# A change to a kernel

A Trainium2 kernel in Tile for eight cores. Each change is traced through the code before it is run; then its result is given, and at the end why.

## The inputs

From the reference program:

~~~python
kernel_name = 'mk_prb_d1_jaxref_r8_6bd542'
~~~

The reference program's inputs, by name, type and shape, before any split over the cores:

~~~text
L0_attn_x: bfloat16 [8, 512, 128]
L0_attn_delta: bfloat16 [128, 2, 1]
L0_attn_alpha: bfloat16 [128, 2, 1]
L0_attn_beta: bfloat16 [128, 2, 1]
L0_attn_gamma: bfloat16 [128, 2]
L0_attn_omega: bfloat16 [128]
L0_ffn_Wg: bfloat16 [4, 128, 4]
L0_ffn_bg: bfloat16 [4, 4]
L0_ffn_W1: bfloat16 [4, 128, 512]
L0_ffn_b1: bfloat16 [4, 512]
L0_ffn_W2: bfloat16 [4, 512, 128]
L0_ffn_b2: bfloat16 [4, 128]
~~~

## The kernel

This version passes the check below.

~~~python
from contextlib import ExitStack
import concourse.bass as bass
from concourse import mybir
from concourse.kernels.custom_comms.operand import get_peer_info
from concourse.libnrt import ArmIdentity
from concourse.masks import make_identity
BF = mybir.dt.bfloat16
F32 = mybir.dt.float32
ALU = mybir.AluOpType
ACTF = mybir.ActivationFunctionType
ENG = mybir.EngineType
P = 128
C = 4
E = 4
J = 4
R = 4
ORDER = (1, 2, 3, 0)
LASTE = ORDER[-1]
ARMS = 128
def input_shard_spec():
    return {"L0_attn_x": (("core_a", "core_b", "hbm"), None, None)}
def rank0_of(arm):
    base = arm.logical - arm.logical % 8
    for k in range(ARMS):
        a = ArmIdentity(k, n=ARMS)
        if a.logical == base:
            return a.pa
    raise AssertionError
def kernel(tc, ins, outs):
    nc = tc.nc
    out = outs[0]
    with ExitStack() as ctx:
        const = ctx.enter_context(tc.sbuf_pool(name="const", bufs=1))
        work = ctx.enter_context(tc.sbuf_pool(name="work", bufs=2))
        hpool = ctx.enter_context(tc.sbuf_pool(name="hpool", bufs=6))
        ps_h = ctx.enter_context(tc.psum_pool(name="ps_h", bufs=4))
        ps_y = ctx.enter_context(tc.psum_pool(name="ps_y", bufs=2))
        ps_c = ctx.enter_context(tc.psum_pool(name="ps_c", bufs=1))
        ps_m = ctx.enter_context(tc.psum_pool(name="ps_m", bufs=1))
        x_sb = const.tile([P, C, P], BF, name="x_sb")
        xin = ins["L0_attn_x"][0].rearrange("(p c) d -> p c d", c=C)
        w1 = const.tile([P, E, 512], BF, name="w1")
        w2 = const.tile([P, E, J, P], BF, name="w2")
        prm = const.tile([P, 9], BF, name="prm")
        b1 = const.tile([P, E, J], BF, name="b1")
        wg = const.tile([P, R, E], BF, name="wg")
        bgb = const.tile([P, R, E], BF, name="bgb")
        b2r = const.tile([P, P], BF, name="b2r")
        bd = const.tile([P, C, P], BF, name="bd")
        ident = const.tile([P, P], BF, name="ident")
        every = [const.tile([P, 7, 256], BF, name=f"every{h}") for h in range(2)]
        def load_w(e):
            nc.sync.dma_start(w1[:, e, :], ins["L0_ffn_W1"][e])
            nc.sync.dma_start(w2[:, e], ins["L0_ffn_W2"][e].rearrange("(p j) h -> p j h", j=J))
        nc.sync.dma_start(x_sb[:, 0:2, :], xin[:, 0:2, :])
        nc.sync.dma_start(x_sb[:, 2:4, :], xin[:, 2:4, :])
        load_w(ORDER[0])
        nc.sync.dma_start(b1[:], ins["L0_ffn_b1"].rearrange("e (p j) -> p e j", j=J))
        nc.sync.dma_start(wg[:], ins["L0_ffn_Wg"].rearrange("r h e -> h r e"))
        nc.sync.dma_start(bgb[:].rearrange("p r e -> p (r e)"), ins["L0_ffn_bg"].rearrange("(o r) e -> o (r e)", o=1).to_broadcast([P, R * E]))
        nc.sync.dma_start(prm[:, 0:2], ins["L0_attn_delta"].rearrange("d n o -> d (n o)"))
        nc.sync.dma_start(prm[:, 2:4], ins["L0_attn_alpha"].rearrange("d n o -> d (n o)"))
        load_w(ORDER[1])
        nc.sync.dma_start(prm[:, 4:6], ins["L0_attn_beta"].rearrange("d n o -> d (n o)"))
        nc.sync.dma_start(prm[:, 6:8], ins["L0_attn_gamma"][:, :])
        nc.sync.dma_start(prm[:, 8:9], ins["L0_attn_omega"].rearrange("(d o) -> d o", o=1))
        warm = const.tile([P, P], BF, name="warm")
        nc.vector.memset(warm[:], 0.0)
        eps = const.tile([P, 1], F32, name="eps")
        nc.vector.memset(eps[:], 1e-5)
        nc.vector.memset(b2r[:], 0.0)
        make_identity(nc, ident[:])
        nc.vector.memset(every[0][:], 0.0)
        nc.gpsimd.memset(every[1][:], 0.0)
        nc.gpsimd.memset(bd[:], 0.0)
        sel = const.tile([P, P], BF, name="sel")
        nc.gpsimd.memset(sel[:], 0.0)
        for g in range(4):
            nc.gpsimd.memset(sel[32 * g : 32 * g + 1, :], 1.0)
        cwpad = const.tile([P, C, 32], BF, name="cwpad")
        nc.gpsimd.memset(cwpad[:], 0.0)
        for g in range(4):
            nc.sync.dma_start(b2r[32 * g : 32 * g + E, :], ins["L0_ffn_b2"][:, :])
        load_w(ORDER[2])
        load_w(ORDER[3])
        cc = ctx.enter_context(tc.collective(replica_groups=[list(range(8))], shared_outs=[every[0][:], every[1][:]], sems=2))
        b1f = const.tile([P, E, J], F32, name="b1f")
        curbank = ps_c.tile([P, 512], F32, name="curbank")
        curps = [curbank[:, h * 256 : h * 256 + 256] for h in range(2)]
        base = const.tile([P, C, P], F32, name="base")
        xn = const.tile([P, C, P], BF, name="xn")
        q = const.tile([P, 2], F32, name="q")
        cf = const.tile([P, 3], F32, name="cf")
        diag = const.tile([P, 3, P], BF, name="diag")
        sc = const.tile([P, 2, 512], BF, name="sc")
        xt = const.tile([P, P, C], BF, name="xt")
        xt2 = xt[:].rearrange("h p c -> h (p c)")
        ms = tc.manual_schedule(engines={ENG.PE, ENG.Activation, ENG.DVE})
        ctx.enter_context(ms)
        wps = ps_m.tile([P, 4, P], F32, name="wps", tag="m")
        for i in range(9):
            nc.tensor.matmul(wps[:], warm[:], warm[:].rearrange("p (o m) -> p o m", o=1).to_broadcast([P, 4, P]), start=(i == 0), stop=(i == 8), skip_group_check=True)
        gdum = work.tile([P, 1], F32, name="gdum")
        nc.scalar.activation(gdum[:], eps[:], ACTF.Sqrt)
        st = work.tile([P, C, 6], F32, name="st")
        mv = work.tile([P, C, 2], F32, name="mv")
        rstd = work.tile([P, C], F32, name="rstd")
        for half in range(2):
            cs = (2 * half, 2 * half + 1)
            for c in cs:
                nc.vector.bn_stats(st[:, c, :], x_sb[:, c, :])
            for c in cs:
                nc.vector.bn_aggr(mv[:, c, :], st[:, c, :])
            nc.scalar.activation(rstd[:, cs[0] : cs[0] + 2], mv[:, cs[0] : cs[0] + 2, 1], ACTF.Sqrt, bias=eps[:])
        for half in range(2):
            cs = (2 * half, 2 * half + 1)
            nc.vector.reciprocal(rstd[:, cs[0] : cs[0] + 2], rstd[:, cs[0] : cs[0] + 2])
            for c in cs:
                nc.vector.tensor_scalar(xn[:, c, :], x_sb[:, c, :], mv[:, c, 0:1], rstd[:, c : c + 1], ALU.subtract, ALU.mult)
        nc.scalar.activation(gdum[:], eps[:], ACTF.Gelu_apprx_tanh)
        curT = None
        def new_cur():
            nonlocal curT
            curT = work.tile([P, 512], BF, name="curT")
        def tr(src_c, half, first=False):
            for i in range(2):
                nc.tensor.matmul(curps[half][:, i * P : (i + 1) * P], src_c(2 * half + i), ident[:], start=(first and half == 0 and i == 0), stop=True, skip_group_check=True)
        def copy_cur(half):
            nc.vector.tensor_copy(curT[:, half * 256 : half * 256 + 256], curps[half])
        new_cur()
        for half in range(2):
            tr(lambda c: xn[:, c, :], half, first=True)
            copy_cur(half)
            if half == 0:
                nc.vector.tensor_copy(b1f[:], b1[:])
        units = []
        for e in ORDER:
            if e in (ORDER[0], LASTE):
                for half in range(2):
                    for j in range(J):
                        units.append((e, j, half))
            else:
                for j in range(J):
                    units.append((e, j, None))
        NU = len(units)
        all_units = [(r,) + u for r in range(R) for u in units]
        hps = {}
        cur_of = {}
        ytile = {}
        cwt = {}
        def span(half):
            return (0, 512) if half is None else (half * 256, half * 256 + 256)
        def emit_w1(k):
            r, e, j, half = all_units[k]
            a, b = span(half)
            t = ps_h.tile([P, 512], F32, name="h_ps")
            nc.tensor.matmul(t[:, 0 : b - a], w1[:, e, j::J], curT[:, a:b], start=True, stop=True)
            hps[k] = t
        hmt = {}
        cwb = {}
        def emit_act(k):
            r, e, j, half = all_units[k]
            a, b = span(half)
            hm = hpool.tile([P, 512], BF, name="hm")
            nc.scalar.activation(hm[:, 0 : b - a], hps.pop(k)[:, 0 : b - a], ACTF.Gelu_apprx_tanh, bias=b1f[:, e, j : j + 1])
            hmt[k] = hm
        def emit_scale(k):
            r, e, j, half = all_units[k]
            sm = hpool.tile([P, 256], BF, name="sm")
            (nc.gpsimd if j < 2 else nc.vector).tensor_tensor(sm[:], hmt[k][:, 0:256], cwb[r][:, half * 256 : half * 256 + 256], ALU.mult)
            hmt[k] = sm
        def emit_w2(k):
            r, e, j, half = all_units[k]
            hm = hmt.pop(k)
            if e == LASTE and r < R - 1:
                nc.tensor.matmul(curps[half], w2[:, e, j, :], hm[:], start=False, stop=True, skip_group_check=True)
                return
            key = (r, e, half if e == LASTE else None)
            first = key not in ytile
            if first:
                ytile[key] = ps_y.tile([P, C, P], F32, name="y_ps")
            y = ytile[key]
            a, b = span(half)
            cs = range(a // P, b // P)
            for c in cs:
                yc = c - (2 * half if e == LASTE else 0)
                nc.tensor.matmul(y[:, yc, :], hm[:, c * P - a : c * P - a + P], w2[:, e, j, :], start=(first and c == cs[0]), stop=(j == J - 1), skip_group_check=True)
        lgps = {}
        def emit_logits(r, half):
            if half == 0:
                lgps[r] = ps_m.tile([P, C, E], F32, name="lg_ps", tag="m")
            for c in (2 * half, 2 * half + 1):
                nc.tensor.matmul(lgps[r][:, c, :], curT[:, c * P : (c + 1) * P], wg[:, r, :], start=(c == 0), stop=True, skip_group_check=True)
        gate = {}
        def emit_gate1(r):
            lg = work.tile([P, C, E], F32, name="lg")
            nc.vector.tensor_tensor(lg[:], lgps[r][:], bgb[:, r : r + 1, :].to_broadcast([P, C, E]), ALU.add)
            hi = work.tile([P, C, 2], F32, name="hi")
            lo = work.tile([P, C, 2], F32, name="lo")
            nc.vector.tensor_tensor(hi[:], lg[:, :, 0:2], lg[:, :, 2:4], ALU.max)
            nc.vector.tensor_tensor(lo[:], lg[:, :, 0:2], lg[:, :, 2:4], ALU.min)
            m = work.tile([P, C, 4], F32, name="m")
            nc.vector.tensor_tensor(m[:, :, 0], hi[:, :, 0], hi[:, :, 1], ALU.max)
            nc.vector.tensor_tensor(m[:, :, 1], hi[:, :, 0], hi[:, :, 1], ALU.min)
            nc.vector.tensor_tensor(m[:, :, 2], lo[:, :, 0], lo[:, :, 1], ALU.max)
            nc.vector.tensor_tensor(m[:, :, 1], m[:, :, 1], m[:, :, 2], ALU.max)
            nc.vector.tensor_tensor(m[:, :, 2], m[:, :, 0], m[:, :, 1], ALU.add)
            d = work.tile([P, C, E], F32, name="d")
            nc.vector.scalar_tensor_tensor(d[:], lg[:], 2.0, m[:, :, 2:3].to_broadcast([P, C, E]), ALU.mult, ALU.subtract)
            msk = work.tile([P, C, E], F32, name="msk")
            nc.vector.tensor_tensor(msk[:], lg[:], m[:, :, 1:2].to_broadcast([P, C, E]), ALU.is_ge)
            gate[r] = (d, msk)
        def emit_gate_act(r):
            d, msk = gate[r]
            t = work.tile([P, C, E], F32, name="t")
            nc.scalar.activation(t[:], d[:], ACTF.Tanh, scale=0.5)
            gate[r] = (t, msk)
        def emit_gate2(r):
            t, msk = gate[r]
            nc.vector.tensor_scalar(t[:], t[:], 0.5, 0.5, ALU.mult, ALU.add)
            cw = work.tile([P, C, E], F32, name="cw")
            nc.vector.tensor_tensor(cw[:], t[:], msk[:], ALU.mult)
            nc.vector.tensor_copy(cwpad[:, :, 0:E], cw[:])
            gate[r] = cw
        def emit_bd():
            ct = work.tile([P, C, 32], BF, name="ct")
            nc.vector.transpose(ct[:], cwpad[:])
            for g in range(4):
                gs = slice(32 * g, 32 * g + 32)
                nc.gpsimd.tensor_copy(bd[gs, :, gs], ct[gs, :, :])
        def emit_b2(half):
            nc.tensor.matmul(curps[half], b2r[:], bd[:, 2 * half : 2 * half + 2, :], start=False, stop=True, skip_group_check=True)
        def emit_cwb(r):
            t = ps_m.tile([P, 512], F32, name="cb_ps", tag="m")
            nc.tensor.matmul(t[:], sel[:], bd[:].rearrange("p c n -> p (c n)"), start=True, stop=True)
            s_ = work.tile([P, 512], BF, name="cwb")
            nc.vector.tensor_copy(s_[:], t[:])
            cwb[r] = s_
        bz = {}
        def emit_curtok(c):
            if c == 0:
                bz[0] = ps_m.tile([P, C, P], F32, name="bz", tag="m")
            nc.tensor.matmul(bz[0][:, c, :], curT[:, c * P : (c + 1) * P], ident[:], start=(c == 0), stop=False, skip_group_check=True)
        def emit_bz():
            for c in range(C):
                nc.tensor.matmul(bz[0][:, c, :], bd[:, c, :], b2r[:], start=False, stop=True, skip_group_check=True)
        prod = {}
        def emit_prod(r, e):
            y = ytile[(r, e, None)]
            pr = work.tile([P, C, P], BF, name=f"pr{e}")
            nc.vector.tensor_tensor(pr[:], y[:], gate[r][:, :, e : e + 1].to_broadcast([P, C, P]), ALU.mult)
            prod[(r, e)] = pr
        def emit_sum(r, c):
            e = ORDER[2]
            if c == 0:
                prod[(r, "t")] = work.tile([P, C, P], BF, name="s012")
            nc.vector.scalar_tensor_tensor(prod[(r, "t")][:, c, :], ytile[(r, e, None)][:, c, :], gate[r][:, c, e : e + 1], S01[r][:, c, :], ALU.mult, ALU.add)
        def emit_add(r, a, b, name):
            s = work.tile([P, C, P], BF, name=name)
            nc.vector.tensor_tensor(s[:], a[:], b[:], ALU.add)
            return s
        S01 = {}
        zt = {}
        def attn_params():
            th = work.tile([P, 4], F32, name="th")
            nc.scalar.activation(th[:], prm[:, 0:4], ACTF.Tanh, scale=0.5)
            sg = work.tile([P, 4], F32, name="sg")
            nc.gpsimd.tensor_scalar(sg[:], th[:], 0.5, 0.5, ALU.mult, ALU.add)
            nc.gpsimd.tensor_tensor(q[:], sg[:, 0:2], sg[:, 2:4], ALU.mult)
            nc.gpsimd.tensor_scalar(q[:], q[:], -1.0, 1.0, ALU.mult, ALU.add)
            nc.gpsimd.tensor_tensor(cf[:, 0:2], sg[:, 0:2], prm[:, 4:6], ALU.mult)
            nc.gpsimd.tensor_tensor(cf[:, 0:2], cf[:, 0:2], prm[:, 6:8], ALU.mult)
            nc.gpsimd.tensor_scalar(cf[:, 0:2], cf[:, 0:2], 0.5 * (0.5**0.5), None, ALU.mult)
            nc.gpsimd.tensor_scalar(cf[:, 2:3], prm[:, 8:9], 0.5, None, ALU.mult)
            for n in range(3):
                nc.gpsimd.tensor_scalar(diag[:, n, :], ident[:], cf[:, n : n + 1], None, ALU.mult)
        def attn_scan(n):
            nc.vector.tensor_tensor_scan(sc[:, n, :], q[:, n : n + 1].to_broadcast([P, 512]), xt2, 0.0, ALU.mult, ALU.add)
        def attn_pe(c):
            if c == 0:
                zt["z"] = ps_m.tile([P, C, P], F32, name="z_ps", tag="m")
            for n in range(3):
                src = xt2 if n == 2 else sc[:, n, :]
                nc.tensor.matmul(zt["z"][:, c, :], src[:, c::C], diag[:, n, :], start=(c == 0 and n == 0), stop=(n == 2), skip_group_check=True)
        def attn_act():
            tz = work.tile([P, C, P], F32, name="tz")
            nc.scalar.activation(tz[:], zt["z"][:], ACTF.Tanh)
            zt["t"] = tz
        def attn_dve():
            tz = zt["t"]
            nc.vector.scalar_tensor_tensor(tz[:], tz[:], 1.0, zt["z"][:], ALU.add, ALU.mult)
            nc.gpsimd.tensor_tensor(base[:], x_sb[:], tz[:], ALU.add)
        res = [const.tile([P, 2, P], BF, name=f"res{h}") for h in range(2)]
        def final_half(half):
            y = ytile[(R - 1, LASTE, half)]
            cw = gate[R - 1]
            for i in range(2):
                c = 2 * half + i
                nc.vector.scalar_tensor_tensor(res[half][:, i, :], y[:, i, :], cw[:, c, LASTE : LASTE + 1], base[:, c, :], ALU.mult, ALU.add)
        LA = 4
        emit_w1(0)
        nc.gpsimd.tensor_copy(xt[:, :, 0:2], curT[:, 0:256].rearrange("h (c p) -> h p c", c=2))
        emit_w1(1)
        emit_logits(0, 0)
        emit_w1(2)
        emit_w1(3)
        emit_logits(0, 1)
        nc.gpsimd.tensor_copy(xt[:, :, 2:4], curT[:, 256:512].rearrange("h (c p) -> h p c", c=2))
        emit_gate1(0)
        NT = len(all_units)
        for k in range(NT):
            r, e, j, half = all_units[k]
            i = k % NU
            last = r == R - 1
            emit_act(k)
            if r == 0 and i == 1:
                attn_params()
            if i == 8:
                emit_gate_act(r)
                emit_gate2(r)
            if r == 2 and i == 11:
                attn_act()
                attn_dve()
            if last or i < 16:
                emit_w2(k)
                if k + LA < NT:
                    emit_w1(k + LA)
            else:
                if i == 16:
                    emit_sum(r, 0)
                    emit_sum(r, 1)
                emit_scale(k)
                if i == 20:
                    new_cur()
                    emit_sum(r, 2)
                    copy_cur(0)
                    emit_sum(r, 3)
                emit_w1(k + LA)
                if i in (17, 21):
                    emit_b2(i // 21)
                if i in (18, 22):
                    s012 = prod[(r, "t")]
                    tr(lambda c: s012[:, c, :], i // 22)
                if i == 18:
                    emit_w2(k - 2)
                if i == 19:
                    for kk in range(k - 2, k + 1):
                        emit_w2(kk)
                if i == 23:
                    emit_logits(r + 1, 0)
                if i >= 20:
                    emit_w2(k)
                if i == 23:
                    copy_cur(1)
            if i == 0 and r > 0:
                emit_logits(r, 1)
                emit_gate1(r)
            if r == 2 and 4 <= i <= 7:
                attn_pe(i - 4)
            if last and 3 <= i <= 6:
                emit_curtok(i - 3)
            if r == 0 and i == 5:
                attn_scan(0)
            if r == 1 and i == 5:
                attn_scan(1)
            if i == 9:
                emit_bd()
                emit_prod(r, ORDER[0])
            if i == 11:
                emit_prod(r, ORDER[1])
                S01[r] = emit_add(r, prod[(r, ORDER[0])], prod[(r, ORDER[1])], "s01")
            if last:
                if i == 12:
                    emit_bz()
                    nc.vector.tensor_tensor(base[:], base[:], bz[0][:], ALU.add)
                    nc.vector.tensor_tensor(base[:], base[:], S01[r][:], ALU.add)
                if i == 15:
                    emit_prod(r, ORDER[2])
                    nc.vector.tensor_tensor(base[:], base[:], prod[(r, ORDER[2])][:], ALU.add)
                if i in (19, 23):
                    final_half(i // 23)
                continue
            if i == 11:
                emit_cwb(r)
        for arm in tc.SwitchCoreId([ENG.Pool], n=ARMS):
            rank = arm.logical % 8
            root = rank0_of(arm)
            if rank == 0:
                cc.wait_entry_barrier(synchronizes=[])
                for h in range(2):
                    cc.wait_inc(cc.sems[h], sum(bin(m).count("1") for m in masks_to(arm)), acquire=[every[h][:]])
            else:
                info = get_peer_info(arm.pa, root)
                for h in range(2):
                    cc.remote_dma(every[h][:, rank - 1, :], res[h][:].rearrange("p c h -> p (c h)"), remote_sem=cc.sems[h], pid=info.peer_pid, routing_id=info.peer_routing_id, dma_engine_mask=info.peer_dma_mask)
        outv = out.rearrange("b (p c) d -> p b (c d)", c=C)
        for h in range(2):
            cols = slice(h * 256, h * 256 + 256)
            nc.scalar.dma_start(outv[:, 0, cols], res[h][:].rearrange("p c h -> p (c h)"))
            nc.sync.dma_start(outv[:, 1:8, cols], every[h][:])
def masks_to(root_arm):
    res = []
    for k in range(ARMS):
        a = ArmIdentity(k, n=ARMS)
        if a.logical // 8 == root_arm.logical // 8 and a.logical % 8:
            res.append(get_peer_info(a.pa, root_arm.pa).peer_dma_mask)
    assert len(res) == 7
    return res
~~~

## The check

Each version is built for the chip and then run in the instruction-level simulator with its race detector on. The run must end, and the outputs must be finite and agree with the reference within bounds. A version can fail by a data race, a semaphore race, a deadlock, NaN or inf, wrong values, a read of memory that it has not written, or a refusal by the build. The simulator fills memory that was never written with NaN and refuses most reads of bytes that still belong to an earlier tile. Tile gives a tile its slot at its first write; tiles of one tag take their slots in the order in which the code first writes them, while other ready work may be reordered; a deadlock over slots is found when the kernel is built.

## Change 1, to the kernel above

~~~diff
--- before.py
+++ after.py
@@ -36,7 +36,6 @@
         ps_h = ctx.enter_context(tc.psum_pool(name="ps_h", bufs=4))
         ps_y = ctx.enter_context(tc.psum_pool(name="ps_y", bufs=2))
         ps_c = ctx.enter_context(tc.psum_pool(name="ps_c", bufs=1))
-        ps_m = ctx.enter_context(tc.psum_pool(name="ps_m", bufs=1))
         x_sb = const.tile([P, C, P], BF, name="x_sb")
         xin = ins["L0_attn_x"][0].rearrange("(p c) d -> p c d", c=C)
         w1 = const.tile([P, E, 512], BF, name="w1")
@@ -85,8 +84,8 @@
         load_w(ORDER[3])
         cc = ctx.enter_context(tc.collective(replica_groups=[list(range(8))], shared_outs=[every[0][:], every[1][:]], sems=2))
         b1f = const.tile([P, E, J], F32, name="b1f")
-        curbank = ps_c.tile([P, 512], F32, name="curbank")
-        curps = [curbank[:, h * 256 : h * 256 + 256] for h in range(2)]
+        curt = [ps_c.tile([P, 256], F32, name=f"curps{h}") for h in range(2)]
+        curps = [t[:] for t in curt]
         base = const.tile([P, C, P], F32, name="base")
         xn = const.tile([P, C, P], BF, name="xn")
         q = const.tile([P, 2], F32, name="q")
@@ -97,7 +96,7 @@
         xt2 = xt[:].rearrange("h p c -> h (p c)")
         ms = tc.manual_schedule(engines={ENG.PE, ENG.Activation, ENG.DVE})
         ctx.enter_context(ms)
-        wps = ps_m.tile([P, 4, P], F32, name="wps", tag="m")
+        wps = ps_y.tile([P, 4, P], F32, name="wps", tag="y")
         for i in range(9):
             nc.tensor.matmul(wps[:], warm[:], warm[:].rearrange("p (o m) -> p o m", o=1).to_broadcast([P, 4, P]), start=(i == 0), stop=(i == 8), skip_group_check=True)
         gdum = work.tile([P, 1], F32, name="gdum")
@@ -124,7 +123,7 @@
             curT = work.tile([P, 512], BF, name="curT")
         def tr(src_c, half, first=False):
             for i in range(2):
-                nc.tensor.matmul(curps[half][:, i * P : (i + 1) * P], src_c(2 * half + i), ident[:], start=(first and half == 0 and i == 0), stop=True, skip_group_check=True)
+                nc.tensor.matmul(curps[half][:, i * P : (i + 1) * P], src_c(2 * half + i), ident[:], start=(first and i == 0), stop=True, skip_group_check=True)
         def copy_cur(half):
             nc.vector.tensor_copy(curT[:, half * 256 : half * 256 + 256], curps[half])
         new_cur()
@@ -153,7 +152,7 @@
         def emit_w1(k):
             r, e, j, half = all_units[k]
             a, b = span(half)
-            t = ps_h.tile([P, 512], F32, name="h_ps")
+            t = ps_h.tile([P, 512], F32, name="h_ps", tag="h")
             nc.tensor.matmul(t[:, 0 : b - a], w1[:, e, j::J], curT[:, a:b], start=True, stop=True)
             hps[k] = t
         hmt = {}
@@ -167,7 +166,7 @@
         def emit_scale(k):
             r, e, j, half = all_units[k]
             sm = hpool.tile([P, 256], BF, name="sm")
-            (nc.gpsimd if j < 2 else nc.vector).tensor_tensor(sm[:], hmt[k][:, 0:256], cwb[r][:, half * 256 : half * 256 + 256], ALU.mult)
+            (nc.gpsimd if j == 0 else nc.vector).tensor_tensor(sm[:], hmt[k][:, 0:256], cwb[r][:, half * 256 : half * 256 + 256], ALU.mult)
             hmt[k] = sm
         def emit_w2(k):
             r, e, j, half = all_units[k]
@@ -178,7 +177,7 @@
             key = (r, e, half if e == LASTE else None)
             first = key not in ytile
             if first:
-                ytile[key] = ps_y.tile([P, C, P], F32, name="y_ps")
+                ytile[key] = ps_y.tile([P, C, P], F32, name="y_ps", tag="y")
             y = ytile[key]
             a, b = span(half)
             cs = range(a // P, b // P)
@@ -188,7 +187,7 @@
         lgps = {}
         def emit_logits(r, half):
             if half == 0:
-                lgps[r] = ps_m.tile([P, C, E], F32, name="lg_ps", tag="m")
+                lgps[r] = ps_y.tile([P, C, E], F32, name="lg_ps", tag="y")
             for c in (2 * half, 2 * half + 1):
                 nc.tensor.matmul(lgps[r][:, c, :], curT[:, c * P : (c + 1) * P], wg[:, r, :], start=(c == 0), stop=True, skip_group_check=True)
         gate = {}
@@ -231,7 +230,7 @@
         def emit_b2(half):
             nc.tensor.matmul(curps[half], b2r[:], bd[:, 2 * half : 2 * half + 2, :], start=False, stop=True, skip_group_check=True)
         def emit_cwb(r):
-            t = ps_m.tile([P, 512], F32, name="cb_ps", tag="m")
+            t = ps_y.tile([P, 512], F32, name="cb_ps", tag="y")
             nc.tensor.matmul(t[:], sel[:], bd[:].rearrange("p c n -> p (c n)"), start=True, stop=True)
             s_ = work.tile([P, 512], BF, name="cwb")
             nc.vector.tensor_copy(s_[:], t[:])
@@ -239,7 +238,7 @@
         bz = {}
         def emit_curtok(c):
             if c == 0:
-                bz[0] = ps_m.tile([P, C, P], F32, name="bz", tag="m")
+                bz[0] = ps_h.tile([P, C, P], F32, name="bz", tag="h")
             nc.tensor.matmul(bz[0][:, c, :], curT[:, c * P : (c + 1) * P], ident[:], start=(c == 0), stop=False, skip_group_check=True)
         def emit_bz():
             for c in range(C):
@@ -278,7 +277,7 @@
             nc.vector.tensor_tensor_scan(sc[:, n, :], q[:, n : n + 1].to_broadcast([P, 512]), xt2, 0.0, ALU.mult, ALU.add)
         def attn_pe(c):
             if c == 0:
-                zt["z"] = ps_m.tile([P, C, P], F32, name="z_ps", tag="m")
+                zt["z"] = ps_h.tile([P, C, P], F32, name="z_ps", tag="h")
             for n in range(3):
                 src = xt2 if n == 2 else sc[:, n, :]
                 nc.tensor.matmul(zt["z"][:, c, :], src[:, c::C], diag[:, n, :], start=(c == 0 and n == 0), stop=(n == 2), skip_group_check=True)
@@ -318,7 +317,7 @@
             if i == 8:
                 emit_gate_act(r)
                 emit_gate2(r)
-            if r == 2 and i == 11:
+            if r == 2 and i == 13:
                 attn_act()
                 attn_dve()
             if last or i < 16:
@@ -330,35 +329,43 @@
                     emit_sum(r, 0)
                     emit_sum(r, 1)
                 emit_scale(k)
-                if i == 20:
+                if i < 20:
+                    emit_w1(k + LA)
+                if i == 19:
+                    emit_sum(r, 2)
+                    emit_sum(r, 3)
                     new_cur()
-                    emit_sum(r, 2)
-                    copy_cur(0)
-                    emit_sum(r, 3)
-                emit_w1(k + LA)
-                if i in (17, 21):
-                    emit_b2(i // 21)
-                if i in (18, 22):
+                if i == 17:
+                    emit_b2(0)
+                    emit_b2(1)
+                if i == 18:
                     s012 = prod[(r, "t")]
-                    tr(lambda c: s012[:, c, :], i // 22)
-                if i == 18:
+                    tr(lambda c: s012[:, c, :], 0)
                     emit_w2(k - 2)
                 if i == 19:
                     for kk in range(k - 2, k + 1):
                         emit_w2(kk)
-                if i == 23:
-                    emit_logits(r + 1, 0)
-                if i >= 20:
+                    copy_cur(0)
+                if i == 20:
+                    emit_w2(k)
+                    emit_w1(k + LA)
+                    tr(lambda c: s012[:, c, :], 1)
+                if i == 21:
+                    emit_w2(k)
+                    emit_w1(k + LA)
+                if i >= 22:
                     emit_w2(k)
                 if i == 23:
                     copy_cur(1)
+                    emit_w1(k + LA - 1)
+                    emit_w1(k + LA)
+                    emit_logits(r + 1, 0)
             if i == 0 and r > 0:
                 emit_logits(r, 1)
                 emit_gate1(r)
-            if r == 2 and 4 <= i <= 7:
-                attn_pe(i - 4)
-            if last and 3 <= i <= 6:
-                emit_curtok(i - 3)
+            if r == 2 and i == 10:
+                for c in range(C):
+                    attn_pe(c)
             if r == 0 and i == 5:
                 attn_scan(0)
             if r == 1 and i == 5:
@@ -371,6 +378,8 @@
                 S01[r] = emit_add(r, prod[(r, ORDER[0])], prod[(r, ORDER[1])], "s01")
             if last:
                 if i == 12:
+                    for c in range(C):
+                        emit_curtok(c)
                     emit_bz()
                     nc.vector.tensor_tensor(base[:], base[:], bz[0][:], ALU.add)
                     nc.vector.tensor_tensor(base[:], base[:], S01[r][:], ALU.add)
@@ -380,7 +389,7 @@
                 if i in (19, 23):
                     final_half(i // 23)
                 continue
-            if i == 11:
+            if i == 13:
                 emit_cwb(r)
         for arm in tc.SwitchCoreId([ENG.Pool], n=ARMS):
             rank = arm.logical % 8
~~~

### Trace

1. The hunks, in order.
 - `ps_m` is removed, which frees one PSUM bank.
 - `curbank` (one bank, two halves) becomes `curps0` and `curps1`, two `[P, 256]` F32 tiles in `ps_c`.
 - `wps`, `lg_ps` and `cb_ps` move to `ps_y` tag "y" (2 slots), shared with `y_ps`. `bz` and `z_ps` move to `ps_h` tag "h" (4 slots), shared with `h_ps`.
 - `tr` sets `start=(first and i == 0)` for each half.
 - `emit_scale` uses Pool only for `j == 0`.
 - `attn_act`/`attn_dve` move from i=11 to i=13; `attn_pe` becomes one burst at i=10.
 - The tail i=16..23 is reordered: sums, `new_cur`, copies, `emit_b2`, `tr` and the lookahead `emit_w1`.
 - `emit_curtok` moves to i=12, and `emit_cwb` from i=11 to i=13.

2. PSUM banks. `ps_h` takes 4 and `ps_y` 2. The two `ps_c` tiles have different names, as `every0`/`every1` do in a bufs=1 pool and both stay live. Each 1 KiB tile pads to a bank, so `ps_c` takes 2. The total is 4+2+2 = 8, exactly the chip's eight.

3. Do the written-bits of `curps` survive the split? The Trainium skill (PSUM) says a `first_mm` clears the bits of its whole bank. With two banks, each half needs its own start: `tr` at i=0 of each half clears its bank and writes columns 0-127, then i=1 finds clear bits and overwrites 128-255. Later `emit_b2`, `tr` and `emit_w2` use `start=False` and add. The old single start would have left bank 1 uncleared; the new condition supplies it.

4. Tag "y", first-write order in round 0: `wps`, `lg0`, y1, y2, y3, `cb`, `lg1`. `wps` has no reader and is done after nine matmuls.
 - y1 (i=0) takes the `wps` slot.
 - y2 (i=8) needs `lg0` read: `emit_gate1(0)` stands before the loop.
 - y3 (i=12) needs y1 read: `emit_prod(r, ORDER[0])` at i=9.
 - `cb` (i=13) needs y2 read: `emit_prod(r, ORDER[1])` at i=11.
 - `lg1` (i=23) needs a slot: `cb` was copied at i=13 and y3 was last read by the sums at i=19.
 - Round 1's y1 at i=0 comes before `emit_logits(r, 1)`; it takes the other slot, free since i=19. y2 at i=8 waits for `emit_gate1` at i=0.

 No wait points at a reader placed behind it on PE or DVE. At i=11 `cb` would have found y2 still unread ahead of its own place only if it stood earlier; at i=13 it does not.

5. Tag "y" in round 3: y3 at i=12, LASTE half 0 at i=16, half 1 at i=20. There is no `cb`, because `continue` precedes it. Half 0 takes y2's slot (free after i=11). Half 1 takes y3's, read by `emit_prod(r, ORDER[2])` at i=15. Every request is met by an earlier read.

6. Tag "h" with `z_ps`, r=2, i=10. After `emit_w1(14)` the slots hold 11, 12, 13, 14, so z's first matmul waits for `act(11)`, written later in the code. Is that a cycle? `act(11)` is on Activation, needs only `w1(11)`, already issued on PE, and an `hm` slot, with hm(5) consumed by `w2(5)`. It does not depend on z. PE then meets `w1(15)`, needing `act(12)`, and `w1(16)`, needing `act(13)`; both h tiles were already written. `w1(17)` needs `act(14)` or z's release. Activation's order is act 13, `attn_act`, act 14, and `attn_act` needs only z's matmuls, which precede all these on PE. DVE reaches `attn_dve` after the prod of y2, whose `w2(11)` precedes `w1(15)`. The `cwb` copy follows `attn_dve` on DVE, so a PE wait at `w1(17)` does not involve it. PE idles but no cycle forms.

7. `bz`, r=3, i=12: the slots hold 13..16 and `bz` waits for `act(13)`, which needs `w1(13)` only. `w1(17)` then waits for `act(14)` or the DVE `base` add. The add's PSUM input `bz` is written by `emit_curtok` and `emit_bz`, both earlier on PE. `curT` is still round 3's, since the last round never calls `new_cur`. `bd` was rebuilt at i=9. The c=0 start clears the bits; c=1..3 overwrite, and `emit_bz` adds to set bits.

8. The tail, r=0, k=16..23.
 - k=16, 17, 18, 19 issue w1(20..23), all before `new_cur` at i=19, so they read the old `curT` half 1.
 - At i=19 `copy_cur(0)` follows `w2(17..19)`; `b2(0)` at i=17, `tr(…, 0)` and `w2(16)` at i=18 are before it. All of half 0 is in.
 - w1(24) at k=20, w1(25) at k=21, then k=23 issues 26 and 27. None is skipped or doubled, and all four are half 0 of the new round.
 - `copy_cur(1)` at i=23 follows `b2(1)` (i=17), `tr(…, 1)` (i=20) and w2(20..23).
 - `w1(28)` is half 1, at the next i=0, after that copy.

9. Does `s012` at i=20 hold chunks 2 and 3? The name was bound at i=18 to the same tile; sums 2 and 3 stand at i=19 on DVE, before the `tr`. `tr(…, 0)` reads only chunks 0 and 1, written at i=16. `cwb` is written at i=13 and first read at i=16.

10. DVE/PE order in the tail: DVE runs scale 17, 18, 19, sums 2 and 3, `copy_cur(0)`, scale 21, 22, 23, `copy_cur(1)`. `copy_cur(0)` waits for PE's `w2(19)`, which needs scale 17-19 ahead of it, and Pool's scale 16. Pool's scale 20 waits for `act(20)` only, with w1(20) long issued. The waits all run forward.

11. Bank conflicts: while DVE copies `curps0`, PE adds to `curps1`, a different bank. Reuse of `curps0` at the next i=17 conflicts with the earlier copy, a tracked dependence. `new_cur` reuses the slot of the tile two rounds back, whose Pool reads into `xt` are tracked too.

12. Legality: `emit_scale` on VectorE has two SBUF inputs starting at partition 0, the same quadrant. Pool touches no PSUM in the changed lines. The remote copy and its waits are unaltered.

13. Weighing: the riskiest new access is z's first write into tag "h" at r=2, i=10, where the slot's release is coded later. It closes because `nc.scalar.activation(hm[:, 0 : b - a], hps.pop(k)[:, 0 : b - a], …)` for k=11 depends on nothing behind z. The slot orders, written-bits and `curT` halves all agree, so the version is expected to pass.

Verdict before the run: it passes the check (chance of passing: 88 in 100).

### Result

The version passed the check.

## Why change 1 passed

A near version read memory that it had not written, or went out of bounds:

~~~text
concourse.bass_interp.WorkerFailure: Worker process crashed during simulation: 1 (exit code 1), 2 (exit code 1), 3 (exit code 1), 4 (exit code 1), 5 (exit code 1), 6 (exit code 1), 7 (exit code 1), 8 (exit code 1)
Worker 1 raised RuntimeError: Attempt to read data for sbuf tensor curT_437 (id: 77) accessed memory that's uninitialized
(The other workers' errors are in this exception's `raised`, and on stderr.)
~~~

From that version to this one:

~~~diff
--- before.py
+++ after.py
@@ -330,10 +330,10 @@
                     emit_sum(r, 1)
                 emit_scale(k)
+                if i < 20:
+                    emit_w1(k + LA)
                 if i == 19:
                     emit_sum(r, 2)
                     emit_sum(r, 3)
                     new_cur()
-                if i < 20:
-                    emit_w1(k + LA)
                 if i == 17:
                     emit_b2(0)
~~~

The tightest place is i=19 of a tail. At k=19, `emit_w1(k + LA)` issues unit 23, a unit of the current round's LASTE half 1, and `emit_w1` reads whatever `curT` names when it is called: `curT[:, a:b]` with a:b = 256:512.

The printed version calls it under `if i < 20:` ahead of `new_cur()`, so unit 23 reads the old tile, whose half 1 was filled before this round's half-1 units began.

The near version called `new_cur()` first. Unit 23 then read columns 256:512 of the fresh tile, which only `copy_cur(1)` at i=23 fills, later in the code. On the first tail that matmul has no writer before it, which fits the message: a read of `sbuf tensor curT_437` that is `uninitialized`. The message does not name the instruction, but these are the only lines that differ, and at i=16 to 18 the move changes nothing, so the read by unit 23 at i=19 is the one it can have broken.

The rule comes from the code: `emit_w1` looks up the Python name `curT` when it is called. The later lookaheads agree with it: units 24 to 27 are half-0 units of the next round, issued after `copy_cur(0)`, and unit 28 follows `copy_cur(1)`. In the kernel before the change, `new_cur()` stood at i=20, after unit 23 had been issued at i=19.

On a chip. No chip run of this version is shown, and a pass in the simulator leaves that open.

The trace in hindsight. The forecast was right. Step 8 decided it: "all before `new_cur` at i=19, so they read the old `curT` half 1", the exact order the near version broke.

Step 4 has one muddled sentence, "At i=11 `cb` would have found y2 still unread ahead of its own place only if it stood earlier". In the old code `emit_cwb` at i=11 stood after `emit_prod(r, ORDER[1])`, so y2's read already preceded it; the verdict does not use this. Step 11's "the tile two rounds back" holds: `work` has bufs=2.

The pass settles the open points on the bank total of 8 and the slot orders of tags "y" and "h" when the kernel is built, and the separate start bits per half in `tr` in the simulator only.

To carry over. When a change moves a rebinding such as `new_cur()` among lookahead calls that read the name, list for each call which unit and columns it reads and whether that binding's tile has them written by then.
